# A change to a kernel

A Trainium2 kernel in raw Bass. Each change is traced through the code before it is run; then its result is given, and at the end why.

## The inputs

The reference program's inputs, by name, type and shape:

~~~text
x: float32 [3125, 256]
src: int32 [53125]
dst: int32 [53125]
L0_gnn_W_gcn: float32 [256, 256]
L0_gnn_b_gcn: float32 [256]
L0_gnn_W_V: float32 [256, 256]
L0_ffn_W_gat: float32 [256, 16]
L0_ffn_att_src: float32 [4, 4]
L0_ffn_att_dst: float32 [4, 4]
L0_ffn_b_gat: float32 [16]
L0_ffn_ln_gamma: float32 [16]
L0_ffn_ln_beta: float32 [16]
L0_ffn_W1: float32 [4, 256, 512]
L0_ffn_b1: float32 [4, 512]
L0_ffn_W2: float32 [4, 512, 256]
L0_ffn_b2: float32 [4, 256]
L0_ffn_edge_index: int32 [2, 32768]
L1_gnn_W1: float32 [256, 256]
L1_gnn_b1: float32 [256]
L1_gnn_W2: float32 [256, 256]
L1_gnn_att_src: float32 [256]
L1_gnn_att_dst: float32 [256]
L1_gnn_b2: float32 [256]
L1_ffn_Wr: float32 [256, 8]
L1_ffn_br: float32 [8]
L1_ffn_W1: float32 [8, 256, 256]
L1_ffn_b1: float32 [8, 256]
L1_ffn_g1: float32 [8, 256]
L1_ffn_be1: float32 [8, 256]
L1_ffn_m1: float32 [8, 256]
L1_ffn_v1: float32 [8, 256]
L1_ffn_W2: float32 [8, 256, 256]
L1_ffn_b2: float32 [8, 256]
L1_ffn_g2: float32 [8, 256]
L1_ffn_be2: float32 [8, 256]
L1_ffn_m2: float32 [8, 256]
L1_ffn_v2: float32 [8, 256]
L1_ffn_Wo: float32 [8, 256, 256]
L1_ffn_bo: float32 [8, 256]
L2_gnn_W0: float32 [256, 256]
L2_gnn_a_src0: float32 [4, 64]
L2_gnn_a_dst0: float32 [4, 64]
L2_gnn_b0: float32 [256]
L2_gnn_gamma0: float32 [256]
L2_gnn_beta0: float32 [256]
L2_gnn_W1: float32 [256, 256]
L2_gnn_a_src1: float32 [1, 256]
L2_gnn_a_dst1: float32 [1, 256]
L2_gnn_b1: float32 [256]
L2_ffn_gate_w: float32 [256, 8]
L2_ffn_gate_b: float32 [8]
L2_ffn_w1: float32 [8, 256, 1024]
L2_ffn_b1: float32 [8, 1024]
L2_ffn_w2: float32 [8, 1024, 256]
L2_ffn_b2: float32 [8, 256]
L3_gnn_W1: float32 [256, 256]
L3_gnn_b1: float32 [256]
L3_gnn_g1: float32 [256]
L3_gnn_be1: float32 [256]
L3_gnn_W2: float32 [256, 256]
L3_gnn_b2: float32 [256]
L3_gnn_g2: float32 [256]
L3_gnn_be2: float32 [256]
L3_gnn_W3: float32 [512, 256]
L3_gnn_b3: float32 [256]
L3_gnn_g3: float32 [256]
L3_gnn_be3: float32 [256]
L3_gnn_W4: float32 [256, 256]
L3_gnn_b4: float32 [256]
L3_gnn_g4: float32 [256]
L3_gnn_be4: float32 [256]
L3_gnn_W5: float32 [256, 256]
L3_gnn_b5: float32 [256]
L3_gnn_g5: float32 [256]
L3_gnn_be5: float32 [256]
L3_ffn_router_w1: float32 [256, 128]
L3_ffn_router_b1: float32 [128]
L3_ffn_router_w2: float32 [128, 6]
L3_ffn_router_b2: float32 [6]
L3_ffn_expert_w1: float32 [6, 256, 256]
L3_ffn_expert_b1: float32 [6, 256]
L3_ffn_expert_w2: float32 [6, 256, 256]
L3_ffn_expert_b2: float32 [6, 256]
L3_ffn_expert_w3: float32 [6, 256, 256]
L3_ffn_expert_b3: float32 [6, 256]
~~~

## The kernel

This version passes the check below. Parts that the changes do not touch are left out, as marked.

~~~python
from contextlib import ExitStack, contextmanager
import concourse.bass as bass
from concourse import mybir
F32 = mybir.dt.float32
I32 = mybir.dt.int32
U32 = mybir.dt.uint32
U8 = mybir.dt.uint8
BF16 = mybir.dt.bfloat16
F32R = mybir.dt.float32r
ALU = mybir.AluOpType
ACT = mybir.ActivationFunctionType
AX = mybir.AxisListType.X
ds = bass.ds
P = 128
N = 3125
T = -(-N // P)
NP = T * P
D = 256
KD = D // P
G1 = 5
N2 = 2048
T2 = N2 // P
G2 = 4
E1 = 53125
NCH1 = -(-E1 // P)
E2 = 32768
NCH2 = E2 // P
FAR = -1e30
SLOPE = 0.2
ROUTED = 8 * 512
# ... lines 31 to 39 stand in the diff
def stage(nc, name, *names):
    with ExitStack() as cx:
        sems = [cx.enter_context(nc.semaphore(f"{name}_{s}", num=SEM0 + i)) for i, s in enumerate(names)]
        with nc.Block() as block:
            yield (block, *sems)
        nc.all_engine_barrier(sems_to_clear=range(SEM0, SEM0 + len(names)))
class Link:
    def __init__(self, eng, sem):
        self.eng, self.sem, self.n = eng, sem, 0
    def __call__(self, ins):
        self.n += 1
        ins.then_inc(self.sem, 1)
        self.eng.wait_ge(self.sem, self.n)
class Scope:
    def __init__(self, nc, tag):
        self.nc, self.tag, self.cx = nc, tag, ExitStack()
    def __enter__(self):
        return self
    def __exit__(self, *a):
        return self.cx.__exit__(*a)
    def sb(self, name, shape, dt=F32):
        return self.cx.enter_context(self.nc.sbuf_tensor(f"{self.tag}_{name}", shape, dt))
    def ps(self, name, shape, dt=F32):
        return self.cx.enter_context(self.nc.psum_tensor(f"{self.tag}_{name}", shape, dt))
def across(vec, n):
    return vec.rearrange("(o n) -> o n", o=1).to_broadcast([P, n])
def over_last(ap, n):
    a, t = ap.shape
    return ap.rearrange("p (t o) -> p t o", o=1).to_broadcast([a, t, n])
def over_mid(ap, t):
    a, n = ap.shape
    return ap.rearrange("p (o n) -> p o n", o=1).to_broadcast([a, t, n])
class Order:
    def __init__(self, n_edges, n_pad, sorted_cols):
        self.n_pad, self.w = n_pad, sorted_cols
        self.blocks = sorted_cols // P
        self.given = -(-n_edges // P)
        self.full = -(-n_edges // sorted_cols)
    def buffers(self, s):
        w = self.w
        self.x = s.sb(f"x{w}", [P, 2, w + 2])
        self.runs = s.sb(f"runs{w}", [P, 2, w // 2 + w])
        self.first = s.sb(f"first{w}", [P, w])
        self.same = s.sb(f"same{w}", [P, w])
        self.near = s.sb(f"near{w}", [P, w], I32)
        self.ends = s.sb(f"ends{w}", [P, 2])
        self.row = s.sb(f"row{w}", [1, 2, 64 + P])
        self.carry = s.sb(f"carry{w}", [P, 1])
        self.near_key = s.sb(f"near_key{w}", [P, w]) if w == 512 else None
        self.heavy = s.sb(f"heavy{w}", [P, 3])
    def share(self, o):
        w = self.w
        self.x = o.x[:, :, 0:w + 2]
        self.runs = o.runs[:, :, (o.w - w) // 2:o.w // 2 + w]
        self.first, self.same, self.near = o.first[:, 0:w], o.same[:, 0:w], o.near[:, 0:w]
        self.ends, self.row, self.carry, self.near_key, self.heavy = o.ends, o.row, o.carry, None, None
    def banks(self, s):
        self.pt = s.ps(f"pt{self.w}", [P, 2, 512])
        self.few = s.ps(f"few{self.w}", [P, 2, 512])
    def column(self, j):
        return j % self.blocks, j // self.blocks
def sort_edges(nc, c, block, o, ids, sems, ready, more, cell, count, indeg=None, degree=None, turned_cell=None):
    step, turned, copied, few_ps, cells_ps, cells_ready = sems
    n_start = 4 if indeg is None else 5
    w, nb = o.w, o.blocks
    x, pt, few = o.x, o.pt, o.few
    far_key = float(1 << 24) - 2.0
    depth = w.bit_length() - 1
    def flat(b):
        return x[:, b, 1:w + 1]
    n_local = 2 * sum(range(1, depth + 1))
    def steps_before(m):
        return n_start + n_local + 2 * sum(i + depth for i in range(1, m))
    @block.tensor
    def _(pe):
        cur = (n_local // 2 + 1) % 2
        more(pe)
        if indeg is not None:
            for k in range(indeg.first):
                indeg.pe_sum(pe, "act", k, first=(k == 0))
# ... lines 120 to 420 left out
        pt = s.ps("pt", [P, ngr, 4 * P])
# ... lines 422 to 498 left out
        pt = s.ps("pt", [P, 4, KD, 2 * P])
# ... lines 500 to 562 left out
def turn_tiles(pe, nm, pt, ident, turned, out, written=None):
# ... lines 564 to 573 left out
def copy_turned(act, pt, fm, turned, out, bias=None, func=ACT.Identity):
# ... lines 575 to 586 left out
        pt = s.ps("pt", [P, 4, KD, 2 * P])
# ... lines 588 to 791 left out
        both = s.sb("both", [P, n_parts * heads, nt])
# ... lines 793 to 795 left out
        pt = s.ps("pt", [P, 4, 512])
# ... lines 797 to 885 left out
        self.after, unit_of = {}, {}
# ... lines 887 to 891 left out
        self.before = {}
# ... lines 893 to 1427 left out
        pt = s.ps("pt", [n, 4, 4 * P])
# ... lines 1429 to 1443 left out
def experts(nc, tag, c, fm, x, gate, n_e, layers, last_w, last_bias, beside=None):
# ... lines 1445 to 1448 left out
    with Scope(nc, tag) as s:
# ... lines 1450 to 1454 left out
        py = s.ps("py", [P, 4, 512])
        nl = len(layers)
        with stage(nc, tag, "gate_in", "hid_ready", *[f"act{i}" for i in range(nl)], "y_ready", "y_free") as (
# ... lines 1458 to 1491 left out
            def _(pe):
# ... lines 1493 to 1497 left out
                with pe.Fori(0, T // G1) as g:
                    pe.wait_ge(gate_in, g + 1)
                    for tt in range(G1):
                        pe.wait_ge(y_free, g * ny_all + max(tt + 2, 5))
                        pe.matmul(py[:, tt % 4, 0:D], gate_c[:, tt * P:(tt + 1) * P], last_bias[:],
                                  start=True, stop=True).then_inc(y_ready, 1)
                    nb, ny = 0, G1
                    for kind, e in order:
                        if kind == "y":
                            wait_acted(pe, g, parts.index((nl - 1, e, k_last - 1)))
                            for tt in range(G1):
                                pe.wait_ge(y_free, g * ny_all + (ny + 2))
                                for k in range(k_last):
                                    last = pe.matmul(py[:, ny % 4, 0:D], hid[-1][:, e % nh[-1], k, tt * P:(tt + 1) * P],
# ... lines 1512 to 1540 left out
            def _(dve):
                with dve.Fori(0, T // G1) as g:
                    ny = 0
                    for e in range(-1, n_e):
                        for tt in range(G1):
# ... lines 1546 to 1548 left out
                            if e < 0:
                                ins = dve.tensor_tensor(xt, py[:, ny % 4, 0:D], xt, ALU.add)
                            else:
                                ins = dve.scalar_tensor_tensor(
                                    out=xt, in0=py[:, ny % 4, 0:D], scalar=gate[:, ds(g * G1 + tt, 1), e], in1=xt,
# ... lines 1554 to 1556 left out
def experts_apart(nc, tag, fm, n_e, w1, b1, w2, b2, parts, besides):
    half, chunk, m_all = G1 * P // 2, G1 * P, 2 * KD
    turns = [(g, e) for g in range(T // G1) for e in range(n_e)]
    with Scope(nc, tag) as s:
# ... lines 1561 to 1563 left out
        py = s.ps("py", [P, 4, 512])
        with stage(nc, tag, "hid_ps", "hid_ready", "y_ps", "y_read", "part_out0", "part_out1") as (
# ... lines 1566 to 1579 left out
            def _(pe):
# ... lines 1581 to 1593 left out
                for i, (g, e) in enumerate(turns):
# ... lines 1595 to 1597 left out
                    for tt in range(G1):
# ... lines 1599 to 1601 left out
                        for k in range(m_all):
                            last = pe.matmul(py[:, n % 4, 0:D], hid[:, i % 2, k, tt * P:(tt + 1) * P], w2[:, e, k, :],
# ... lines 1604 to 1616 left out
            def _(dve):
                for i, (g, e) in enumerate(turns):
                    if i >= 2:
                        dve.wait_ge(part_out[i % 2], 16 * (i // 2))
                    for tt in range(G1):
                        n = i * G1 + tt
                        dve.wait_ge(y_ps, n + 1)
                        dve.tensor_tensor(part[:, i % 2, tt, :], py[:, n % 4, 0:D], b2[:, e, :], ALU.add).then_inc(y_read, 1)
# ... lines 1625 to 1789 left out
def build(nc, a, out):
# ... lines 1791 to 1796 left out
    with Scope(nc, "all") as top:
# ... lines 1798 to 1824 left out
        per3 = (NP + 6 * (BLOCK - 1)) // BLOCK
        c.few_in = nc.dram_tensor("few_in", (2 * per3 * BLOCK, WIDE), F32, kind="Internal").ap()
        c.few_out = nc.dram_tensor("few_out", (2 * NP, D), F32, kind="Internal").ap()
        c.few_landed = [top.cx.enter_context(nc.semaphore(f"few{i}_landed")) for i in range(2)]
        c.res_landed = [top.cx.enter_context(nc.semaphore(f"res{i}_landed")) for i in range(HELD)]
# ... lines 1830 to 2305 left out
def routed_experts(nc, tag, c, a, x, xn, put, ne, room, fh):
    f = "L2_ffn_"
    rt = room // P
# ... lines 2309 to 2311 left out
    with Scope(nc, tag) as s:
# ... lines 2313 to 2316 left out
        rows = s.sb("rows", [P, 2, rt, D + 2])
        cols = s.sb("cols", [P, 2, KD, room])
        hid = s.sb("hid", [P, 2, mh, room])
        res = s.sb("res", [P, 2, rt, D])
        ids = s.sb("ids", [P, 2, rt], U32)
# ... lines 2322 to 2325 left out
        pt = s.ps("pt", [P, KD, room])
        ph = s.ps("ph", [P, 4, room])
        py = s.ps("py", [P, 2, 512])
        with stage(nc, tag, "nought_set", "b1_in", "w_in0", "w_in1", "rows_in0", "rows_in1", "turned", "cols_ready", "hid_ps",
# ... lines 2330 to 2335 left out
            def _(sp):
# ... lines 2337 to 2351 left out
                for e in range(2, ne):
                    sp.wait_ge(y_read, (e - 1) * rt)
                    load_weights(e % 2, e)
                    sp.wait_ge(res_ready, (e - 1) * rt)
# ... lines 2356 to 2362 left out
            def _(pool):
# ... lines 2364 to 2370 left out
                for e in range(ne):
                    for t in range(rt):
                        pool.wait_ge(res_ready, e * rt + t + 1)
# ... lines 2374 to 2376 left out
                for b in range(2):
                    pool.wait_ge(back_landed[b], 16 * rt * (ne // 2))
                pool.sem_inc(stored, 1)
            @block.scalar
            def _(act):
                act.wait_ge(b1_in, 16)
                for e in range(ne):
                    for m in range(mh):
                        act.wait_ge(hid_ps, e * mh + m + 1)
                        if e >= 2 and m == 0:
                            act.wait_ge(y_ps, (e - 1) * rt)
# ... lines 2388 to 2390 left out
            def _(pe):
                def turn_rows(e):
# ... lines 2393 to 2395 left out
                    for k in range(KD):
                        for t in range(rt):
# ... lines 2398 to 2400 left out
                for e in range(ne):
# ... lines 2402 to 2414 left out
                    for t in range(rt):
                        if e * rt + t >= 2:
                            pe.wait_ge(y_read, e * rt + t - 1)
                        for m in range(mh):
                            last = pe.matmul(py[:, t % 2, 0:D], hid[:, b, m, t * P:(t + 1) * P], w2[:, b, m, :],
# ... lines 2420 to 2422 left out
            def _(dve):
# ... lines 2424 to 2432 left out
                for e in range(ne):
# ... lines 2434 to 2436 left out
                    if e >= 2:
                        dve.wait_ge(back_landed[b], 16 * rt * (e // 2))
                    dve.tensor_copy(ids[:, b, :], rows[:, b, :, D])
                    for t in range(rt):
                        rest = res[:, b, t, :]
                        dve.wait_ge(y_ps, e * rt + t + 1)
                        dve.tensor_tensor(rest, py[:, t % 2, 0:D], b2[:, b, :], ALU.add).then_inc(y_read, 1)
                        dve.wait_ge(y_read, e * rt + t + 1)
# ... lines 2445 to 2497 left out
        pt = s.ps("pt", [P, 8, 512])
# ... lines 2499 to 2515 left out
def l3_ffn(nc, c, a, x, tables, dinv, scatters, out):
    ne = 6
    per = (NP + ne * (BLOCK - 1)) // BLOCK
    f = "L3_ffn_"
    with Scope(nc, "l3f") as s:
# ... lines 2521 to 2523 left out
        with Scope(nc, "l3fr") as q:
# ... lines 2525 to 2530 left out
            layernorm(nc, "l3f_ln", c, x, xn[:, :, 0:D], xt, blank=(
                blank[:], blank[:, :, D:WIDE], [every[:, r:r + 12, :] for r in range(0, 2 * per * BLOCK // P, 12)]))
# ... lines 2533 to 2537 left out
def top2_places(nc, tag, score, ne, per, xn, put, owner):
    n2, most = 2 * ne, -(-NP // BLOCK)
    with Scope(nc, tag) as s:
# ... lines 2541 to 2561 left out
        with stage(nc, tag, "sets", "step", "diff", "expd", "chosen", "summed") as (
                block, sets, step, diff, expd, chosen, summed):
            @block.gpsimd
            def _(pool):
                pool.iota(prio[:], pattern=[[-1, ne]], base=ne, channel_multiplier=0,
                          allow_small_or_imprecise_dtypes=True).then_inc(sets, 1)
                pool.memset(ones[:], 1.0).then_inc(sets, 1)
                pool.memset(upto[:], 1.0).then_inc(sets, 1)
                pool.iota(steps[:], pattern=[[BLOCK, most]], base=0, channel_multiplier=0,
                          allow_small_or_imprecise_dtypes=True).then_inc(sets, 1)
                pool.iota(number[:], pattern=[[1, 2 * per]], base=0, channel_multiplier=0,
                          allow_small_or_imprecise_dtypes=True).then_inc(sets, 1)
                pool.memset(at[:, 0, 0:1], 0.0).then_inc(sets, 1)
                pool.memset(at[:, 1, 0:1], float(per)).then_inc(sets, 1)
                pool.memset(tot[:, 0, :], 0.0).then_inc(sets, 1)
                pool.wait_ge(sets, 8)
                pool.affine_select(out=upto[:], in_=upto[:], compare_op=ALU.is_ge, fill=0.0, base=0,
                                   pattern=[[1, P]], channel_multiplier=-1).then_inc(sets, 1)
                for i in range(2):
                    pool.iota(xn[:, :, D + 2 * i], pattern=[[1, T]], base=i * NP, channel_multiplier=T,
                              allow_small_or_imprecise_dtypes=True)
            @block.vector
            def _(dve):
                link = Link(dve, step)
                dve.wait_ge(sets, 9)
                first_max(dve, link, score, ne, prio, top, one[:, :, 0, :], tmp)
                link(dve.scalar_tensor_tensor(out=score[:], in0=one[:, :, 0, :], scalar=-3e38, in1=score[:], op0=ALU.mult,
                                              op1=ALU.add))
                first_max(dve, link, score, ne, prio, top_b, one[:, :, 1, :], tmp)
                dve.sem_inc(chosen, 1)
                link(dve.tensor_tensor(ratio[:], top_b[:], top[:], ALU.subtract))
                dve.sem_inc(diff, 1)
                dve.wait_ge(summed, 1)
                link(dve.tensor_copy(pos[:].rearrange("p t c e -> p (t c e)"), pp[:, 1, 0:T * n2]))
                for t in range(T):
                    link(dve.tensor_tensor(tot[:, t + 1, :], tot[:, t, :], pos[:, t].rearrange("p c e -> p (c e)"), ALU.add))
                link(dve.tensor_tensor(more[:], over_last(tot[:, T, :], most), over_mid(steps[:], n2), ALU.is_gt))
                link(dve.tensor_reduce(used[:].rearrange("p c e -> p (c e)"), more[:], AX, ALU.add))
                for e in range(1, ne):
                    link(dve.tensor_tensor(at[:, :, e], at[:, :, e - 1], used[:, :, e - 1], ALU.add))
                link(dve.tensor_scalar(base[:], at[:].rearrange("p c e -> p (c e)"), float(BLOCK), -1.0, ALU.mult, ALU.add))
                link(dve.tensor_tensor(pos[:].rearrange("p t c e -> p (t c e)"), pp[:, 0, 0:T * n2],
                                       tot[:, 0:T, :].rearrange("p t e -> p (t e)"), ALU.add))
                link(dve.tensor_tensor(pos[:].rearrange("p t c e -> p t (c e)"), pos[:].rearrange("p t c e -> p t (c e)"),
                                       over_mid(base[:], T), ALU.add))
                link(dve.tensor_tensor(pos[:], pos[:], one[:], ALU.mult))
                link(dve.tensor_reduce(place[:].rearrange("p t c -> p (t c)"), pos[:].rearrange("p t c e -> p (t c) e"), AX, ALU.add))
                link(dve.tensor_copy(put[:], place[:]))
                link(dve.tensor_tensor(ends[:], at[:], used[:], ALU.add))
                for i in range(2):
                    link(dve.tensor_tensor(behind[:, i * per:(i + 1) * per, :], over_last(number[:, i * per:(i + 1) * per], ne),
                                           over_mid(ends[:, i, :], per), ALU.is_ge))
                link(dve.tensor_reduce(last[:], behind[:], AX, ALU.add))
                link(dve.tensor_scalar(last[:], last[:], float(ne - 1), None, ALU.min))
                link(dve.tensor_copy(owner[:], last[:]))
                dve.wait_ge(expd, 1)
                link(dve.tensor_scalar(tmp[:], ratio[:], 1.0, None, ALU.add))
                link(dve.reciprocal(tmp[:], tmp[:]))
                dve.tensor_copy(xn[:, :, D + 1], tmp[:])
                dve.tensor_tensor(xn[:, :, D + 3], ratio[:], tmp[:], ALU.mult)
            @block.scalar
            def _(act):
                act.wait_ge(diff, 1)
                act.activation(ratio[:], ratio[:], ACT.Exp).then_inc(expd, 1)
            @block.tensor
            def _(pe):
                pe.wait_ge(chosen, 1)
                pe.matmul(pp[:, 0, 0:T * n2], upto[:], one[:].rearrange("p t c e -> p (t c e)"), start=True, stop=True)
                pe.matmul(pp[:, 1, 0:T * n2], ones[:], one[:].rearrange("p t c e -> p (t c e)"), start=True, stop=True
                          ).then_inc(summed, 1)
def top2_experts(nc, tag, c, a, x, xn, put, owner, per, out):
    f = "L3_ffn_"
    nb, rt = 2 * per, BLOCK // P
    homes = c.few_out.rearrange("(i p t) d -> p i t d", i=2, p=P)
    full = N // P
    rest = N - full * P
    with Scope(nc, tag) as s:
        w = s.sb("w", [P, RING, 3, KD, D])
        b = s.sb("b", [P, RING, 2, KD])
        b3 = s.sb("b3", [P, RING, D])
        rows = s.sb("rows", [P, RING, rt, WIDE])
        cols = s.sb("cols", [P, 2, KD, BLOCK])
        hid1 = s.sb("hid1", [P, 2, KD, BLOCK])
        hid2 = s.sb("hid2", [P, 2, KD, BLOCK])
        res = s.sb("res", [P, HELD, rt, D])
        ids = s.sb("ids", [P, HELD, rt], U32)
        y = s.sb("y", [P, T, D])
        both = (xn[:, :, 0:D], y[:])
        pt = s.ps("pt", [P, 2, KD, BLOCK])
        ph1 = s.ps("ph1", [P, 2, KD, BLOCK])
        ph2 = s.ps("ph2", [P, 2, KD, BLOCK])
        py = s.ps("py", [P, 2, rt, D])
        names = ["put_done", "turned", "cols_ready", "hid1_ps", "hid1_ready", "hid2_ps", "hid2_ready", "y_ps", "added",
                 "res_ready", "all_put", "x_ready", "out_in"]
        with stage(nc, tag, *names, *[f"w_in{k}" for k in range(RING)], *[f"rows_in{k}" for k in range(RING)],
                   *[f"y_in{g}" for g in range(T // G1)]) as (block, *sems):
            (put_done, turned, cols_ready, hid1_ps, hid1_ready, hid2_ps, hid2_ready, y_ps, added, res_ready, all_put,
             x_ready, out_in) = sems[:13]
            w_in, rows_in, y_in = sems[13:13 + RING], sems[13 + RING:13 + 2 * RING], sems[13 + 2 * RING:]
            @block.sync
            def _(sp):
                def load_rows(i):
                    sp.dma_start(rows[:, i % RING], c.few_in[i * BLOCK:(i + 1) * BLOCK, :].rearrange("(p t) d -> p t d", t=rt)
                                 ).then_inc(rows_in[i % RING], 16)
                for i in range(nb):
                    k = i % RING
                    if i >= RING:
                        sp.wait_ge(res_ready, i - RING + 1)
                        if i % per == 0:
                            sp.wait_ge(put_done, i // per + 1)
                        load_rows(i)
                    e = sp.value_load(owner[0:1, i:i + 1], min_val=0, max_val=5)
                    for j in range(3):
                        sp.dma_start(w[:, k, j], a[f + f"expert_w{j + 1}"][ds(e, 1)].rearrange("o (k p) n -> p (o k) n", p=P)
                                     ).then_inc(w_in[k], 16)
                    with nc.allow_non_contiguous_dma(reason="biases by columns"):
                        for j in range(2):
                            sp.dma_start(b[:, k, j], a[f + f"expert_b{j + 1}"][ds(e, 1), :].rearrange("o (k p) -> p (o k)", p=P)
                                         ).then_inc(w_in[k], 16)
                    sp.dma_start(b3[:, k], a[f + "expert_b3"][ds(e, 1), :].to_broadcast([P, D])).then_inc(w_in[k], 16)
                    if i == RING - 1:
                        sp.wait_ge(put_done, 1)
                        for j in range(RING):
                            load_rows(j)
                sp.wait_ge(all_put, 1)
                for g in range(T // G1):
                    for i in range(2):
                        sp.dma_start(both[i][:, g * G1:(g + 1) * G1, :],
                                     homes[:, i, g * G1:(g + 1) * G1, :]
                                     ).then_inc(y_in[g], 16)
                for g in range(T // G1):
                    sp.wait_ge(x_ready, 2 * (g + 1))
                    n = min(G1, full - g * G1)
                    sp.dma_start(out[g * G1 * P:(g * G1 + n) * P, :].rearrange("(t p) d -> p t d", p=P),
                                 x[:, g * G1:g * G1 + n, :]).then_inc(out_in, 16)
                sp.dma_start(out[full * P:N, :], x[0:rest, full, :]).then_inc(out_in, 16)
                sp.wait_ge(out_in, 16 * (T // G1 + 1))
            @block.gpsimd
            def _(pool):
                pool.wait_ge(c.loaded[0], c.n_loaded[0])
                for i in range(2):
                    for t in range(T):
                        pool.indirect_dma_start(c.few_in, bass.IndirectOffsetOnAxis(ap=put[:, t, i:i + 1], axis=0),
                                                xn[:, t, :], None, bounds_check=nb * BLOCK - 1, oob_is_err=True
                                                ).then_inc(c.few_landed[i], 16)
                    pool.wait_ge(c.few_landed[i], 16 * T)
                    pool.sem_inc(put_done, 1)
                for i in range(nb):
                    pool.wait_ge(res_ready, i + 1)
                    for t in range(rt):
                        pool.indirect_dma_start(c.few_out, bass.IndirectOffsetOnAxis(ap=ids[:, i % HELD, t:t + 1], axis=0),
                                                res[:, i % HELD, t, :], None, bounds_check=2 * NP - 1, oob_is_err=False
                                                ).then_inc(c.res_landed[i % HELD], 16)
                for k in range(HELD):
                    pool.wait_ge(c.res_landed[k], 16 * rt * len(range(k, nb, HELD)))
                pool.sem_inc(all_put, 1)
            @block.tensor
            def _(pe):
                for i in range(nb + 3):
                    if i < nb:
                        pe.wait_ge(rows_in[i % RING], 16 * (i // RING + 1))
                        if i >= 2:
                            pe.wait_ge(cols_ready, i - 1)
                        for k in range(KD):
                            for t in range(rt):
                                last = pe.transpose(pt[:, i % 2, k, t * P:(t + 1) * P],
                                                    rows[:, i % RING, t, k * P:(k + 1) * P], c.ident[:])
                        last.then_inc(turned, 1)
                    j = i - 1
                    if 0 <= j < nb:
                        pe.wait_ge(cols_ready, j + 1)
                        pe.wait_ge(w_in[j % RING], 96 * (j // RING + 1))
                        if j >= 2:
                            pe.wait_ge(hid1_ready, KD * (j - 1))
                        for m in range(KD):
                            for k in range(KD):
                                last = pe.matmul(ph1[:, j % 2, m, :], w[:, j % RING, 0, k, m * P:(m + 1) * P],
# ... lines 2739 to 2741 left out
                    if 0 <= j < nb:
# ... lines 2743 to 2745 left out
                        for m in range(KD):
                            for k in range(KD):
                                last = pe.matmul(ph2[:, j % 2, m, :], w[:, j % RING, 1, k, m * P:(m + 1) * P],
# ... lines 2749 to 2751 left out
                    if j >= 0:
# ... lines 2753 to 2755 left out
                        for t in range(rt):
                            for k in range(KD):
                                last = pe.matmul(py[:, j % 2, t, :], hid2[:, j % 2, k, t * P:(t + 1) * P],
                                                 w[:, j % RING, 2, k, :], start=(k == 0), stop=(k == KD - 1))
                        last.then_inc(y_ps, 1)
            @block.scalar
            def _(act):
                for i in range(nb + 1):
                    j = i
                    if j < nb:
                        for m in range(KD):
# ... lines 2767 to 2769 left out
                            act.activation(hid1[:, j % 2, m, :], ph1[:, j % 2, m, :], ACT.Relu, bias=b[:, j % RING, 0, m:m + 1]
                                           ).then_inc(hid1_ready, 1)
                    j = i - 1
                    if j >= 0:
                        for m in range(KD):
# ... lines 2775 to 2777 left out
                            act.activation(hid2[:, j % 2, m, :], ph2[:, j % 2, m, :], ACT.Relu, bias=b[:, j % RING, 1, m:m + 1]
                                           ).then_inc(hid2_ready, 1)
            @block.vector
            def _(dve):
                for i in range(nb + 3):
# ... lines 2783 to 2788 left out
                    if j >= 0:
                        choice = j // per
                        dve.wait_ge(y_ps, j + 1)
                        if j >= HELD:
                            dve.wait_ge(c.res_landed[j % HELD], 16 * rt * (j // HELD))
                        dve.tensor_tensor(res[:, j % HELD], py[:, j % 2], over_mid(b3[:, j % RING], rt), ALU.add).then_inc(added, 1)
                        dve.tensor_copy(ids[:, j % HELD, :], rows[:, j % RING, :, D + 2 * choice])
                        dve.wait_ge(added, j + 1)
                        for t in range(rt):
                            last = dve.tensor_scalar(res[:, j % HELD, t, :], res[:, j % HELD, t, :],
                                                     rows[:, j % RING, t, D + 2 * choice + 1:D + 2 * choice + 2], None, ALU.mult)
# ... lines 2800 to 2834 left out
~~~

## The check

Each version is built for the chip and then run in the instruction-level simulator with its race detector on. The run must end, and the outputs must be finite and agree with the reference within bounds. A version can fail by a data race, a semaphore race, a deadlock, NaN or inf, wrong values, a read of memory that it has not written, or a refusal by the build. The simulator fills memory that was never written with NaN and refuses most reads of bytes that still belong to an earlier tile.

## Change 1, to the kernel above

~~~diff
--- before.py
+++ after.py
@@ -31,9 +31,9 @@
 WHOLE = 4096.0
 HEAVY = 16
 NOBODY = 1e6
-BLOCK = 2 * P
+BLOCK = P
 WIDE = D + 4
-RING, HELD = 8, 8
+RING, HELD = 10, 10
 NOBODY = 1e6
 SEM0 = 150
 @contextmanager
~~~

### Trace

1. The diff has one hunk with two edits. `BLOCK = P` changes 256 to 128. It touches `rt`, `per`, `per3`, `most`, the row count of `few_in`, the `range(0, 2 * per * BLOCK // P, 12)` pieces, and the widths of `cols`, `hid1`, `hid2`, `pt`, `ph1`, `ph2`, `py`. `RING, HELD = 10, 10` changes 8 to 10. It touches the slots of `w`, `b`, `b3`, `rows`, `res`, `ids`, the semaphores `w_in*` and `rows_in*`, and `c.res_landed`.

2. Block counts. NP = 3200. `per = (3200 + 6*127)//128` = 3962//128 = 30, so `nb` = 60 and `rt` = 1. Are 30 blocks enough for one choice? Six experts need at most floor((3200 + 6*127)/128) = 30 blocks, which is exactly `per`. `per3` is the same formula, so `few_in` has 7680 rows, and `bounds_check=nb * BLOCK - 1` is 7679. `most` = 25 covers one expert that takes every token. The blanking pieces run over 60 in steps of 12, five full pieces. All of this fits.

3. Space in SBUF for `top2_experts`, bytes per partition: w 61440 (was 49152), b3 10240 (was 8192), rows 10400 (was 16640), cols and hids 6144 (was 12288), res 10240 (was 16384), y unchanged. The sum falls from about 128 KB to about 124 KB, so this scope brings no space refusal.

4. Semaphores. The stage names 13 + 10 + 10 + 5 = 38, numbers 150 to 187, below 256. `sems[:13]`, `sems[13:13 + RING]` and the following slices yield 10, 10 and 5. `c.res_landed` has ten entries; how the allocator places them beside the fixed numbers is not printed.

5. Ring trips on sync. At i = 9 the queue waits `put_done` 1 and loads rows 0..9. At i = 10 it waits `res_ready` 1, then loads into slot 0. At i = 30, `i % per == 0` gives `put_done` 2 before the second choice's rows are read. At i = 59 it waits `res_ready` 50. `w_in` gets 6 DMAs × 16 = 96 per use, matching `96 * (j // RING + 1)`. `res` slot 0 at j = 10 waits 16*1*1; the closing wait is 16*1*6 for each slot. No count breaks.

6. PSUM layout. Before, `pt[:, b]` was KD*256*4 = 2048 bytes, one bank per half. Now `pt` is [P, 2, 2, 128] fp32: 2*2*128*4 = 2048 bytes in all, so the halves are 1024 bytes each and lie in one bank. `ph1` and `ph2` shrink the same way. `py` is [P, 2, 1, 256], also 2048 bytes in all, down from 4096. Every double buffer now has both halves in a single bank.

7. Does anything order the tensor engine's write of one half against a read of the other? For `ph1`, PE waits `hid1_ready` ≥ `KD * (j - 1)` before block j. At j = 2 that is 2, meaning both activations of block 0. Block 1's activations read `ph1[:, 1, m, :]` and need only be finished for counts 3 and 4. PE may write `ph1[:, 0, ...]` for block 2 meanwhile. At j = 1 there is no such wait at all, so block 0's activation can meet block 1's matmuls. At j = 30 the wait is 58 (blocks 0..28), leaving block 29's reads open. Do the intervening ph2 matmuls close this? Those before ph1 of block j concern block j-2 or earlier, and their wait lines are left out; their data need reaches only block j-2.

8. The same for `pt`. At i = 1 the guard `if i >= 2` is skipped; the transposes write `pt[:, 1]` right behind `last.then_inc(turned, 1)` of block 0, whose evacuation `cols_ready` only reports later. At i = 2 the wait is `cols_ready` 1, while block 1's copy is not awaited until `pe.wait_ge(cols_ready, j + 1)` further on. The copying lines are left out, but `cols_ready` is plainly their count. For `py` the PE guard is left out; the reader is printed: `dve.tensor_tensor(res[:, j % HELD], py[:, j % 2], ...)`.

9. Is a different address within the bank safe? The Trainium skill, in its PSUM page, says that two engines on one bank and quadrant at once collide even at disjoint columns, raise an error and return wrong reads; the guard must go by bank and quadrant. All these accesses span all four quadrants. The suspicion stands.

10. Accumulation bits: PE runs its groups one after another, each `start` to `stop` in order, so a shared bank does not clear an open group. No wrong value comes from that side.

11. Weighing: block counts, ring waits, space and semaphore numbers hold. The shared banks are met first, at block 1's transposes against block 0's evacuation, and repeat for `ph1`. Expected is a PSUM bank conflict between PE and a reading engine, reported as a race.

Verdict before the run: it fails with a data race (chance of passing: 7 in 100).

### Result

The version failed with a data race.

~~~text
PsumBankConflict: PSUM bank conflict (core 0): DVE READ(l3f_moe_pt) and the earlier PE WRITE(l3f_moe_pt) both use PSUM bank 0, partitions 0-31, and nothing orders them: the earlier instruction is PE instruction #11735 and engine DVE is only synchronized with PE instructions through #11733.
Prior Instruction I-49382 :  PE Matmult out=[dt.float32@l3f_moe_pt_set+384:[[512, 128], [1, 128]]] in=[dt.float32@all_ident_set:[[128, 128], [1, 128]], dt.float32@l3f_moe_rows_set+388:[[2600, 128], [1, 128]]] start_tensor_calc=True stop_tensor_calc=True is_transpose=True tile_size=(128, 128) tile_position=(0, 0)  update:S[l3f_moe_turned]++1
Current Instruction I-51230 : DVE TensorCopy wait:S[l3f_moe_turned]>=1 out=[dt.float32@l3f_moe_cols_set:[[512, 128], [1, 256]]] in=[dt.float32@l3f_moe_pt_set:[[512, 128], [1, 256]]]  update:S[l3f_moe_cols_ready]++1
~~~

## Trying a fix

Step 8 found it: PE #11735, at `+384`, is block 1's second transpose; DVE, synchronized through #11733, reads block 0's half at `turned` 1. `BLOCK = P` put both in bank 0. Each half needs its own bank; `ph1`, `ph2` and `py` share the slip.

~~~diff
--- before.py
+++ after.py
@@ -2648,8 +2648,8 @@
         y = s.sb("y", [P, T, D])
         both = (xn[:, :, 0:D], y[:])
-        pt = s.ps("pt", [P, 2, KD, BLOCK])
-        ph1 = s.ps("ph1", [P, 2, KD, BLOCK])
-        ph2 = s.ps("ph2", [P, 2, KD, BLOCK])
-        py = s.ps("py", [P, 2, rt, D])
+        pt = s.ps("pt", [P, 2, 512 // BLOCK, BLOCK])[:, :, 0:KD, :]
+        ph1 = s.ps("ph1", [P, 2, 512 // BLOCK, BLOCK])[:, :, 0:KD, :]
+        ph2 = s.ps("ph2", [P, 2, 512 // BLOCK, BLOCK])[:, :, 0:KD, :]
+        py = s.ps("py", [P, 2, 512 // D, D])[:, :, 0:rt, :]
         names = ["put_done", "turned", "cols_ready", "hid1_ps", "hid1_ready", "hid2_ps", "hid2_ready", "y_ps", "added",
                  "res_ready", "all_put", "x_ready", "out_in"]
~~~

Each half again starts 2048 bytes after the other, so it has its own bank, and the waits that guard by half guard by bank too. The four tensors take 4096 bytes each, 16 KiB in all, exactly the eight banks used before the change. The views keep the shapes that the users see. The risks left are a left-out line that needs a tensor handle rather than a view, and a later fault in the tight block count; both look small. Chance of passing: 88 in 100.

The patched version passed the check.

The run confirms that the patched version passes the check, with no later fault behind the first; it was not run on a chip. The patch cures the fault by placement: it adds no wait and keeps the overlap and both edits of the change. It gives up half of each PSUM tensor as padding. The `ph1`, `ph2` and `py` lines were tested only together with the `pt` line, so the need for each is not proven. The waits of the tensor engine that guard the halves of `ph2` and `py` stand in left-out lines; that they suffice once each half has its own bank rests on the run, not on printed code.

## Why change 1 failed

The rule that decides the case is that two engines must be ordered per bank and quadrant, whatever the address. It comes from the message and from the Trainium skill's PSUM page. The page reports error status 1004 and wrong reads on trn2, so a chip is exposed whenever the accesses overlap. Before the change `BLOCK = 2 * P` made each half a whole bank, so waits that count by half were enough.

The trace in hindsight. The forecast was right, and for the reported cause. Steps 6 and 8 decided it and hold: the first found the shared bank, the second the pair of blocks that meet in it.

Step 8 took the copying lines as left out; the message shows which engine reads. The `ph1` conflict of step 7 was never reported, since the check stopped first, and it partly rests on left-out `ph2` waits. The patched version separates those banks too. Its pass also settles the block counts, ring waits, space and semaphore doubts for this check.

To carry over. When a block size that sets the inner extent of a double-buffered PSUM tensor shrinks, recompute the bytes of each half against the 2 KiB bank. If two halves now share a bank, check that waits order the engines per bank and not just per half.
